# A change to a kernel

A Trainium2 kernel in raw Bass. Each change is traced through the code before it is run; then its result is given, and at the end why.

## The inputs

From the reference program:

~~~python
kernel_name = 'mk_adj_preln_d2_adj_r2_7d0e90'
~~~

The reference program's inputs, by name, type and shape:

~~~text
x: float32 [16, 512, 128]
adj: float32 [512, 512]
L0_gnn_alpha_train: float32 [512]
L0_gnn_w: float32 [128, 128]
L0_gnn_d: float32 [128]
L0_gnn_fc_in_w: float32 [128, 128]
L0_gnn_fc_in_b: float32 [128]
L1_gnn_Wc: float32 [128, 128]
L1_gnn_bc: float32 [128]
L1_gnn_g1: float32 [128]
L1_gnn_be1: float32 [128]
L1_gnn_Wq: float32 [128, 128]
L1_gnn_Wk: float32 [128, 128]
L1_gnn_Wv: float32 [128, 128]
L1_gnn_Wo: float32 [128, 128]
L1_gnn_bo: float32 [128]
L1_gnn_g2: float32 [128]
L1_gnn_be2: float32 [128]
L1_gnn_W1: float32 [128, 256]
L1_gnn_b1: float32 [256]
L1_gnn_W2: float32 [256, 128]
L1_gnn_b2: float32 [128]
L1_gnn_g3: float32 [128]
L1_gnn_be3: float32 [128]
~~~

## The kernel

This version passes the check below. Parts that the changes do not touch are left out, as marked.

~~~python
from contextlib import ExitStack
from math import comb
import concourse.bass as bass
from concourse import mybir
F32 = mybir.dt.float32
F32R = mybir.dt.float32r
BF16 = mybir.dt.bfloat16
ALU = mybir.AluOpType
ACT = mybir.ActivationFunctionType
AX = mybir.AxisListType
BATCH, N, D = 16, 512, 128
P = 128
NT = N // P
STEPS = 8
DT = 1.0 / STEPS
HEADS = 4
HD = D // HEADS
HID = 2 * D
HT = HID // P
EPS = 1e-5
GROUP = 3
MASKED = 1e30
TINY = 1e-15
UNITS = NT * HEADS
assert (STEPS + 1) == GROUP * GROUP and BATCH % 2 == 0
def at_least(eng, semaphore, value):
    if isinstance(value, int) and value <= 0:
        return
    eng.wait_ge(semaphore, value)
def rounds(eng, body, first_full, after_full, last):
    for r in range(first_full):
        body(r, r % 2, r // 2)
    with eng.Fori(first_full // 2, after_full // 2) as half:
        body(2 * half, 0, half)
        body(2 * half + 1, 1, half)
    for r in range(after_full, last):
        body(r, r % 2, r // 2)
def within(r, low, high):
    return low <= r <= high if isinstance(r, int) else True
class Shared:
    pass
def two_layers(nc, x, adj, alpha, w, d, fc_w, fc_b, Wc, bc, g1, be1, Wq, Wk, Wv, Wo, bo, g2, be2, W1, b1, W2, b2,
# ... lines 43 to 45 left out
    with ExitStack() as whole:
        def tensor(ctx, name, shape, dt=F32):
            return ctx.enter_context(nc.sbuf_tensor(name, shape, dt))
        def sem(name):
            return whole.enter_context(nc.semaphore(name))
        psum = [whole.enter_context(nc.psum_tensor(f"bank{i}", [P, N], F32)) for i in range(8)]
# ... lines 52 to 93 left out
def y_moments(dve, one, y, b, dve_waited):
    at_least(dve, one.mv_ready, b)
    for t in range(NT):
        last = dve.bn_stats(one.stats[:, t, :], y[:, bass.ds(b * N + t * D, D)])
    last.then_inc(one.stats_ready, 1)
    dve.wait_ge(one.stats_ready, b + 1)
    at_least(dve, one.scales, 2 * b)
    dve.sem_inc(dve_waited, 1)
    for t in range(NT):
        last = dve.bn_aggr(one.mv[:, t, :], one.stats[:, t, :])
    last.then_inc(one.mv_ready, 1)
def inverse_root(pool, b, mv, mv_ready, var_eps, rstd, pool_step, used_sem, used, exponent, pool_waited):
    pool.wait_ge(mv_ready, b + 1)
    at_least(pool, pool_step, 2 * b)
    at_least(pool, used_sem, used)
    pool.sem_inc(pool_waited, 1)
    pool.tensor_scalar(var_eps[:, :], mv[:, :, 1], EPS, None, ALU.add).then_inc(pool_step, 1)
    pool.wait_ge(pool_step, 2 * b + 1)
    pool.tensor_tensor(out=rstd[:, :], in0=var_eps[:, :], in1=exponent[:, :], op=ALU.pow).then_inc(pool_step, 1)
def h_scales(pool, one, b, s, exponent, pool_waited):
    inverse_root(pool, b, one.mv, one.mv_ready, one.var_eps, one.rstd[s], one.pool_step, one.h_ready, NT * (b - 1),
                 exponent, pool_waited)
    pool.wait_ge(one.pool_step, 2 * b + 2)
    pool.tensor_tensor(out=one.mean_rstd[:, :], in0=one.mv[:, :, 0], in1=one.rstd[s][:, :],
                       op=ALU.mult).then_inc(one.scales, 1)
    pool.wait_ge(one.scales, 2 * b + 1)
    pool.tensor_tensor(out=one.shift[s][:, :], in0=one.mean_rstd[:, :], in1=one.minus_one[:, :],
                       op=ALU.mult).then_inc(one.scales, 1)
def normalise(act, one, y, b, s, t, used_sem):
    if t == 0:
        act.wait_ge(one.scales, 2 * b + 2)
        at_least(act, used_sem, b - 1)
    act.activation(one.h[s][:, t, :], y[:, bass.ds(b * N + t * D, D)], ACT.Relu,
                   scale=one.rstd[s][:, t:t + 1], bias=one.shift[s][:, t:t + 1]).then_inc(one.h_ready, 1)
def layer0(nc, whole, tensor, sem, psum, x_dram, adj, alpha, w, d, fc_w, fc_b, rows, weights, mlp, one,
           y, adjT, mask, ident, ones, exponent, two_over_lam, waited):
    dve_waited, pool_waited = waited
    with ExitStack() as ctx:
        def sb(name, shape, dt=F32):
            return tensor(ctx, name, shape, dt)
# ... lines 134 to 149 left out
        W = powers[:, 1, 0:D]
        B = sb("B", [P, GROUP, GROUP, D])
        B_parts = [sb(f"B_{part}", [P, GROUP, GROUP, D], F32R) for part in ("hi", "lo")]
        U = sb("U", [P, NT, STEPS + 1])
# ... lines 154 to 157 left out
        S = sb("S", [P, NT, N])
# ... lines 159 to 251 left out
        SQ_BANK = psum[7]
        def FW(k):
            return psum[4 + k // NT][:, k % NT * D:(k % NT + 1) * D] if k < STEPS else SQ_BANK[:, D:2 * D]
        def products(left, right):
            (left_hi, left_lo), (right_hi, right_lo) = left, right
            return (left_hi, right_hi), (left_hi, right_lo), (left_lo, right_hi)
        ident_tiles = ident[:, :].unsqueeze(1).broadcast_to([P, NT, D])
        n_B = sum(STEPS - j for j in range(STEPS))
        def diagonal_of(tile):
            a = tile[:, :, 0:D]
            step = list(map(list, a.ap))
            step[1][0] += D
            return bass.AP(tensor=a.tensor, offset=a.offset, ap=step)
        with nc.Block() as block:
            @block.sync
            def _(sp):
# ... lines 268 to 276 left out
                def load_layer1_weights():
                    for n, row in enumerate(rows):
                        sp.dma_start(one.row_in[:, n, :], row.rearrange("(o d) -> o d", o=1)
                                     ).then_inc(one.rows_loaded, 16)
                    for tile, source in zip((one.Wcs, one.Wqs, one.Wks, one.Wvs, one.Wos), weights):
                        sp.dma_start(tile[:, :], source).then_inc(one.weights_loaded, 16)
                    W1, W2, b1 = mlp
                    sp.dma_start(one.W1s[:, :], W1).then_inc(one.mlp_loaded, 16)
                    sp.dma_start(one.W2s[:, :, :], W2.rearrange("(j p) d -> p j d", p=P)).then_inc(one.mlp_loaded, 16)
                    sp.dma_start(one.b1s[:, :], b1.rearrange("(j p) -> p j", p=P),
                                 allow_slow_non_contiguous=True).then_inc(one.mlp_loaded, 16)
                def load_x(b, s, half):
                    at_least(sp, x0_ready, b - 1)
                    at_least(sp, x_bias_ready, b - 1)
                    sp.dma_start(x_in[s][:, :, :], x_dram[:, bass.ds(b, 1), :, :].rearrange("p b t d -> p (b t) d")
                                 ).then_inc(x_loaded[s], 16)
                    if isinstance(b, int) and b == 1:
                        load_layer1_weights()
                rounds(sp, load_x, 2, BATCH, BATCH)
            @block.gpsimd
            def _(pool):
# ... lines 298 to 304 left out
                def scales(b, s):
# ... lines 306 to 318 left out
                    pool.tensor_scalar(shift_ln[s][:, :], mean_rstd[s][:, :], -1.0, None,
                                       ALU.mult).then_inc(ln_pool, 1)
                def round_(r, s, half):
                    if within(r, 0, BATCH - 2):
                        scales(r + 1, 1 - s)
                    b = r
                    pool.wait_ge(bias_ready, 1)
                    at_least(pool, y_ready, NT * (b - 1))
                    pool.tensor_tensor(out=x_bias[s][:, :, :], in0=x_in[s][:, :, :], in1=bias[:, :, :],
                                       op=ALU.add).then_inc(x_bias_ready, 1)
# ... lines 329 to 334 left out
            def _(pe):
# ... lines 336 to 371 left out
                def U_columns(g):
                    op, first, n_cols = ((P2T, 0, 2), (P3T, 1, 3), (P3T, 4, 2))[g]
                    pe.wait_ge(U_ready, g + 2)
                    for nt in range(NT):
                        for k in range(NT):
                            last = pe.matmul(psum[6 if g == 0 else 0][:, 4 * nt:4 * nt + n_cols],
                                             op[:, k, nt * P:(nt + 1) * P], U[:, k, first:first + n_cols],
                                             start=k == 0, stop=k == NT - 1)
                    last.then_inc(U_psum, 1)
# ... lines 381 to 387 left out
                def bias_rows():
                    pe.wait_ge(U_ready, GROUP + 2)
                    pe.wait_ge(beta_ready, STEPS + 1)
                    for nt in range(NT):
                        pe.transpose(psum[1][0:STEPS + 1, nt * P:(nt + 1) * P], U[:, nt, :], ident[:, :])
                    pe.transpose(psum[2][0:STEPS + 1, 0:D], beta[:, :], ident[:, :]).then_inc(rows_psum, 1)
                def bias_part():
                    pe.wait_ge(rows_ready, 2)
                    for nt in range(NT):
                        last = pe.matmul(psum[3][:, nt * D:(nt + 1) * D], U_rows[:, nt * P:(nt + 1) * P],
                                         beta_rows[:, :], start=True, stop=True)
                    last.then_inc(bias_psum, 1)
                pe.wait_ge(B_step, STEPS + 1 + n_B)
                def square(r, s, mt):
                    if mt == 0:
                        pe.wait_ge(trace_step, 3 * r + 1)
                    else:
                        pe.wait_ge(square_ready, NT * r + mt)
                    for k in range(NT):
                        last = pe.matmul(SQ_BANK[:, :], Sq[s][:, k, mt * P:(mt + 1) * P], Sq[s][:, k, :],
                                         start=k == 0, stop=k == NT - 1)
                    last.then_inc(square_psum, 1)
                def node_product(bank, s, power_parts):
                    for k in range(NT):
                        for n, (x, p) in enumerate(products(x0_parts[s], power_parts)):
                            last = pe.matmul(bank[:, :], x[:, k, :], p[:, k, :], start=k == 0 and n == 0,
                                             stop=k == NT - 1 and n == 2)
                    return last
                def eigenvalue():
# ... lines 417 to 429 left out
                    pe.matmul(psum[4][:, NT:NT + 2], ones[:, :], quotient[:, :], start=True,
                              stop=True).then_inc(quotient_psum, 1)
                def round_(r, s, half):
                    enters, leaves, squares = within(r, 0, BATCH - 1), within(r, 1, BATCH), within(r, 0, BATCH - 1)
                    if isinstance(r, int) and r == 1:
                        pe.wait_ge(B_lo_ready, 1)
# ... lines 436 to 450 left out
                    if squares:
                        pe.wait_ge(trace_part_ready, r + 1)
                        pe.matmul(SQ_BANK[:, 0:1], ones[:, :], trace_part[:, :], start=True,
                                  stop=True).then_inc(trace_psum, 1)
                    if enters:
                        pe.wait_ge(x0_ready, r + 1)
                        at_least(pe, T_lo_ready[0], r)
# ... lines 458 to 480 left out
                    if first:
                        bias_rows()
                        pe.wait_ge(PT_lo_ready, 2)
                    if enters:
                        at_least(pe, T_lo_ready[2], r)
                        node_product(psum[6], s, P2T_parts).then_inc(T_psum[2], 1)
# ... lines 487 to 501 left out
            def _(act):
# ... lines 503 to 513 left out
                def enter(b, s):
                    act.wait_ge(ln_pool, 4 * b + 4)
                    at_least(act, T_psum[2], b - 1)
                    at_least(act, x0_lo_ready, b - 1)
                    for t in range(NT):
                        last = act.activation(x0[s][:, t, :], x_in[s][:, t, :], ACT.Relu,
                                              scale=rstd[s][:, t:t + 1], bias=shift_ln[s][:, t:t + 1])
                    last.then_inc(x0_ready, 1)
                    act.wait_ge(x0_ready, b + 1)
                    act.activation(x0_parts[s][0][:, :, :], x0[s][:, :, :], ACT.Copy).then_inc(x0_hi_ready, 1)
# ... lines 524 to 532 left out
                def T_hi(m, b, s):
                    act.wait_ge(T_psum[m], b + 1)
                    act.activation(T_parts[s][m][0][:, :], psum[4 + m][:, :], ACT.Copy).then_inc(T_hi_ready[m], 1)
                def square_out(r, s, mt):
                    act.wait_ge(square_psum, NT * r + mt + 1)
                    if mt == 0:
                        act.wait_ge(trace_step, 3 * r + 3)
                    act.activation(Sq[1 - s][:, mt, :], SQ_BANK[:, :], ACT.Copy,
                                   scale=trace_inv2[:, 0:1]).then_inc(square_ready, 1)
                def round_(r, s, half):
                    enters, leaves, squares = within(r, 0, BATCH - 1), within(r, 1, BATCH), within(r, 0, BATCH - 1)
                    if leaves:
                        for nt in range(NT):
                            act.wait_ge(C_psum, NT * (r - 1) + nt + 1)
                            act.activation(C2[:, nt, :], psum[nt][:, 2 * D:3 * D], ACT.Copy).then_inc(C2_ready, 1)
                    if enters:
                        T_hi(0, r, s)
                        T_hi(1, r, s)
# ... lines 551 to 558 left out
                    if within(r, 0, BATCH - 2):
                        enter(r + 1, 1 - s)
                    if enters:
                        T_hi(2, r, s)
                    if squares:
# ... lines 564 to 572 left out
            def _(dve):
# ... lines 574 to 618 left out
                dve.tensor_scalar(mask[:, :, :], A[:, :, :], 0.0, MASKED, ALU.is_le, ALU.mult).then_inc(S_ready, 1)
                def x_moments(b, s, half):
                    dve.wait_ge(x_loaded[s], 16 * (half + 1))
                    at_least(dve, mv_ready, b)
                    for t in range(NT):
                        last = dve.bn_stats(stats[:, t, :], x_in[s][:, t, :])
                    last.then_inc(stats_ready, 1)
                    dve.wait_ge(stats_ready, b + 1)
                    at_least(dve, ln_pool, 4 * (b - 1))
                    dve.sem_inc(dve_waited, 1)
                    for t in range(NT):
                        last = dve.bn_aggr(mv[s][:, t, :], stats[:, t, :])
                    last.then_inc(mv_ready, 1)
# ... lines 632 to 665 left out
                def x0_lo(b, s):
                    dve.wait_ge(x0_hi_ready, b + 1)
                    dve.tensor_tensor(out=x0_parts[s][1][:, :, :], in0=x0[s][:, :, :],
                                      in1=x0_parts[s][0][:, :, :].bitcast(F32), op=ALU.subtract
                                      ).then_inc(x0_lo_ready, 1)
                def T_lo(m, b, s):
                    dve.wait_ge(T_hi_ready[m], b + 1)
                    dve.tensor_tensor(out=T_parts[s][m][1][:, :], in0=psum[4 + m][:, :],
                                      in1=T_parts[s][m][0][:, :].bitcast(F32), op=ALU.subtract
                                      ).then_inc(T_lo_ready[m], 1)
                def eigenvalue():
                    dve.tensor_reduce(v[:, :], Sq[0][:, :, :].bitcast(F32), AX.X, ALU.add).then_inc(v_ready, 1)
                    dve.wait_ge(Sv_psum, 1)
                    dve.tensor_copy(Sv[:, :], psum[4][:, 0:NT]).then_inc(Sv_step, 1)
                    dve.wait_ge(Sv_step, 1)
                    dve.tensor_tensor_reduce(scratch4[:, :], v[:, :], Sv[:, :], 1.0, 0.0, ALU.mult, ALU.add,
                                             quotient[:, 0:1]).then_inc(Sv_step, 1)
                    dve.wait_ge(Sv_step, 2)
                    dve.tensor_tensor_reduce(scratch4[:, :], v[:, :], v[:, :], 1.0, 0.0, ALU.mult, ALU.add,
                                             quotient[:, 1:2]).then_inc(Sv_step, 1)
                    for c, bank in enumerate((psum[5], psum[6], psum[7])):
                        cols = min(N, ROWS * D - c * N)
                        dve.wait_ge(one.rows_spread, c + 1)
                        dve.tensor_copy(one.bc_all[:, :, :].rearrange("p r d -> p (r d)")[:, c * N:c * N + cols],
                                        bank[:, 0:cols]).then_inc(one.rows_copied, 1)
                    dve.wait_ge(quotient_psum, 1)
                    dve.tensor_scalar(quotient_all[:, :], psum[4][:, NT:NT + 2], TINY, None, ALU.max).then_inc(lam_step, 1)
                    dve.wait_ge(lam_step, 1)
                    dve.reciprocal(den_inv[:, :], quotient_all[:, 1:2]).then_inc(lam_step, 1)
                    dve.wait_ge(lam_step, 2)
                    dve.tensor_scalar(lam[:, :], quotient_all[:, 0:1], den_inv[:, 0:1], 1e-8, ALU.mult,
                                      ALU.add).then_inc(lam_step, 1)
                    dve.wait_ge(lam_step, 3)
                    dve.reciprocal(lam_inv[:, :], lam[:, :]).then_inc(lam_step, 1)
                    dve.wait_ge(lam_step, 4)
                    dve.tensor_scalar(two_over_lam[:, :], lam_inv[:, :], 2.0, None, ALU.mult).then_inc(lam_step, 1)
                    dve.wait_ge(lam_step, 5)
                    dve.tensor_scalar(adjT[:, :, :], adjT[:, :, :], two_over_lam[:, 0:1], None,
                                      ALU.mult).then_inc(lam_step, 1)
                    dve.wait_ge(lam_step, 6)
                    for t in range(NT):
                        own = adjT[:, t, t * P:(t + 1) * P]
                        last = dve.tensor_tensor(out=own, in0=own, in1=ident[:, :], op=ALU.subtract)
                    last.then_inc(lam_step, 1)
                    for b in range(2):
                        y_moments(dve, one, y, b, dve_waited)
                def round_(r, s, half):
                    enters, leaves, squares = within(r, 0, BATCH - 1), within(r, 1, BATCH), within(r, 0, BATCH - 1)
                    if isinstance(r, int) and r == BATCH:
                        eigenvalue()
                    if squares:
                        dve.wait_ge(trace_psum, r + 1)
                        dve.tensor_scalar(trace[:, :], SQ_BANK[:, 0:1], TINY, None, ALU.max).then_inc(trace_step, 1)
                        dve.wait_ge(trace_step, 3 * r + 1)
                        dve.reciprocal(trace_inv[:, :], trace[:, :]).then_inc(trace_step, 1)
                        dve.wait_ge(trace_step, 3 * r + 2)
                        at_least(dve, square_ready, NT * r)
                        dve.tensor_tensor(out=trace_inv2[:, :], in0=trace_inv[:, :], in1=trace_inv[:, :],
                                          op=ALU.mult).then_inc(trace_step, 1)
                    if enters:
                        T_lo(0, r, s)
                        T_lo(1, r, s)
                    if isinstance(r, int) and r == 0:
                        U_out(1)
                        U_out(2)
                        bias_rows_out()
                    if within(r, 0, BATCH - 2):
                        x_moments(r + 1, 1 - s, half + s)
                    if enters:
                        T_lo(2, r, s)
                    if within(r, 0, BATCH - 2):
                        x0_lo(r + 1, 1 - s)
                    if isinstance(r, int) and r == 0:
                        bias_and_B_out()
                    if leaves:
                        dve.wait_ge(x_bias_ready, r)
                        for nt in range(NT):
                            dve.wait_ge(Y0_psum, NT * (r - 1) + nt + 1)
                            dve.tensor_tensor(out=y[:, bass.ds((r - 1) * N + nt * D, D)], in0=psum[nt][:, 0:D],
                                              in1=x_bias[1 - s][:, nt, :], op=ALU.add).then_inc(y_ready, 1)
                    if squares:
                        dve.wait_ge(square_ready, NT * (r + 1))
                        dve.tensor_tensor_reduce(diagonal[:, :, :], diagonal_of(Sq[1 - s]).bitcast(F32), ident_tiles, 1.0, 0.0,
                                                 ALU.mult, ALU.add, trace_part[:, :]).then_inc(trace_part_ready, 1)
                def U_out(g):
                    first, n_cols = ((2, 2), (4, 3), (7, 2))[g]
                    bank = psum[6 if g == 0 else 0][:, 0:4 * NT]
                    dve.wait_ge(U_psum, g + 1)
                    dve.tensor_copy(U[:, :, first:first + n_cols],
                                    bank.rearrange("p (t c) -> p t c", c=4)[:, :, 0:n_cols]
                                    ).then_inc(U_ready, 1)
                def bias_rows_out():
                    dve.wait_ge(rows_psum, 1)
                    dve.tensor_copy(U_rows[:, :], psum[1][0:STEPS + 1, :]).then_inc(rows_ready, 1)
                    dve.tensor_copy(beta_rows[:, :], psum[2][0:STEPS + 1, 0:D]).then_inc(rows_ready, 1)
                def bias_and_B_out():
                    dve.wait_ge(B_hi_ready, 1)
                    dve.tensor_tensor(out=B_parts[1][:, :, :, :], in0=B[:, :, :, :],
                                      in1=B_parts[0][:, :, :, :].bitcast(F32), op=ALU.subtract).then_inc(B_lo_ready, 1)
                    dve.wait_ge(bias_psum, 1)
                    dve.tensor_copy(bias[:, :, :].rearrange("p t d -> p (t d)"), psum[3][:, :]).then_inc(bias_ready, 1)
                for n, (whole_power, parts) in enumerate(((PT, PT_parts), (P2T, P2T_parts))):
                    dve.wait_ge(PT_hi_ready, n + 1)
                    dve.wait_ge((P2_psum, P3_psum)[n], NT)
                    dve.tensor_tensor(out=parts[1][:, :, :], in0=whole_power[:, :, :],
                                      in1=parts[0][:, :, :].bitcast(F32), op=ALU.subtract).then_inc(PT_lo_ready, 1)
                    if n == 0:
                        x0_lo(0, 0)
                        U_out(0)
                rounds(dve, round_, 2, BATCH - 2, BATCH + 1)
AT_X1, AT_X1T, AT_X1T_OUT, AT_K, AT_Q, AT_K_HI, AT_Q_HI, AT_K_LO, AT_Q_LO = 1, 2, 2, 4, 5, 5, 6, 6, 7
AT_V, AT_V_OUT = 13, 14
AT_CONV, AT_CONV_OUT, AT_Z, AT_Z_OUT, AT_Z_MOMENTS, AT_Z_STD = 5, 9, 10, 11, 12, 14
AT_Y_MOMENTS, AT_H = 9, 12
AT_RINV, AT_SPREAD, AT_SPREAD_OUT, AT_O, AT_PROJ, AT_Z2, AT_Z2_MOMENTS, AT_Z2_STD = 0, 2, 3, 8, 10, 11, 13, 15
TURN_LAG = 3
VALUES_LAG = 8
DVE_COPIES = (0, 1, 2, 7, 15)
RING = 8
TURNED = 8
STACKS = 4
ROWS = 9
def copied(by_dve, batch, unit):
    mine = [u for u in range(UNITS) if (u in DVE_COPIES) == by_dve]
    return len(mine) * batch + sum(u <= unit for u in mine)
def layer1(nc, whole, tensor, sem, psum, one, out_dram, y, adjT, mask, ident, ones, exponent, two_over_lam, waited):
    dve_waited, pool_waited = waited
    Lnorm = adjT
    x2 = tensor(whole, "x2", [P, BATCH * N])
    bc_all = one.bc_all
    h = one.h
    Wcs, Wqs, Wks, Wvs, Wos, W1s, W2s, b1s = (one.Wcs, one.Wqs, one.Wks, one.Wvs, one.Wos, one.W1s, one.W2s,
                                              one.b1s)
    h_ready = one.h_ready
    BC, G1, BE1, BO, G2, BE2, B2, G3, BE3 = range(ROWS)
    def all_tiles(row):
        return bc_all[:, row:row + 1, :].broadcast_to([P, NT, D])
    def flat(t):
        return t[:, :, :].rearrange("p t d -> p (t d)")
    with ExitStack() as ctx:
        def sb(name, shape, dt=F32):
            return tensor(ctx, name, shape, dt)
        stats_b, stats_c = (sb(f"stats_{n}", [P, NT, 6]) for n in "bc")
        mv_b, mv_c = (sb(f"mv_{n}", [P, NT, 2]) for n in "bc")
        ve_b, ve_c = (sb(f"ve_{n}", [P, NT]) for n in "bc")
        rstd_b, rstd_c = (sb(f"rstd_{n}", [P, NT]) for n in "bc")
        convT = sb("convT", [P, N])
        z = sb("z", [P, NT, D])
        z_std = sb("z_std", [P, NT, D])
        z2_std = sb("z2_std", [P, NT, D])
        z_gain = sb("z_gain", [P, NT, D])
        z_norm = sb("z_norm", [P, NT, D])
        x1 = [sb(f"x1_{i}", [P, NT, D]) for i in range(2)]
        x1_bo = [sb(f"x1_bo{i}", [P, NT, D]) for i in range(2)]
        x1T = sb("x1T", [P, N])
        q_parts, k_parts = (sb(n, [P, 2, N], F32R) for n in ("q_parts", "k_parts"))
        q_hi, q_lo, k_hi, k_lo = q_parts[:, 0, :], q_parts[:, 1, :], k_parts[:, 0, :], k_parts[:, 1, :]
        bounce = [[nc.dram_tensor(f"bounce_{n}{i}", (2, P, N), F32, kind="Internal").ap() for i in range(2)]
                  for n in "qk"]
        q_stack = [sb(f"q_stack{i}", [P, HEADS, N], F32R) for i in range(2)]
        k_stack = [sb(f"k_stack{i}", [P, HEADS, N], F32R) for i in range(2)]
        v = [sb(f"v_{i}", [P, NT, D]) for i in range(2)]
        prob = [sb(f"prob{i}", [P, N]) for i in range(RING)]
        low = sb("low", [P, TURNED])
        probT = [sb(f"probT{i}", [P, NT, P]) for i in range(TURNED)]
        row_sums = [sb(f"row_sums{i}", [P, UNITS]) for i in range(2)]
        sums_inv = sb("sums_inv", [P, UNITS])
        rinv = sb("rinv", [P, UNITS * HD])
        spread = sb("spread", [P, N])
        oT = sb("oT", [P, N])
        z2 = sb("z2", [P, NT, D])
        z2_gain = sb("z2_gain", [P, NT, D])
        z_std_ready, z_gain_ready, z_norm_ready, z2_std_ready, z2_gain_ready, sums_inv_ready = (
            sem(n) for n in ("z_std_ready", "z_gain_ready", "z_norm_ready", "z2_std_ready",
                             "z2_gain_ready", "sums_inv_ready"))
        conv_psum, conv_ready = sem("conv_psum"), sem("conv_ready")
        z_psum, z_ready, b_stats, b_mv, b_pool, x1_ready, x1_bo_ready = (
            sem(n) for n in ("z_psum", "z_ready", "b_stats", "b_mv", "b_pool", "x1_ready", "x1_bo_ready"))
        x1T_psum, x1T_ready = sem("x1T_psum"), sem("x1T_ready")
        q_psum, q_hi_ready, q_lo_ready = sem("q_psum"), sem("q_hi_ready"), sem("q_lo_ready")
        k_psum, k_hi_ready, k_lo_ready = sem("k_psum"), sem("k_hi_ready"), sem("k_lo_ready")
        v_psum, v_copied = sem("v_psum"), sem("v_copied")
        q_written, k_written = ([sem(f"{n}_written{i}") for i in range(2)] for n in "qk")
        stacked = [sem(f"stacked{i}") for i in range(2)]
        scores_psum, masked, exp_done, turned_psum = (
            sem(n) for n in ("scores_psum", "masked", "exp_done", "turned_psum"))
        copied_act, copied_dve = sem("copied_act"), sem("copied_dve")
        o_psum, rinv_ready, spread_psum, spread_ready, oT_ready = (
            sem(n) for n in ("o_psum", "rinv_ready", "spread_psum", "spread_ready", "oT_ready"))
        proj_psum, z2_ready, c_stats, c_mv, c_pool, x2_ready = (
            sem(n) for n in ("proj_psum", "z2_ready", "c_stats", "c_mv", "c_pool", "x2_ready"))
        A_BANK, B_BANK = psum[4], psum[5]
        STACK_DMAS = 2 * STACKS * 16
        def parts(r):
            return within(r, 0, BATCH - 1), within(r, 1, BATCH), within(r, 2, BATCH + 1)
        def copy_wait(eng, batch, unit):
            by_dve = unit in DVE_COPIES
            at_least(eng, copied_dve if by_dve else copied_act, copied(by_dve, batch, unit))
        with nc.Block() as block:
            @block.sync
            def _(sp):
                def stack(p, s, half):
                    for n, (tile, ready, parts_of, written) in enumerate((
                            (k_stack, k_lo_ready, k_parts, k_written), (q_stack, q_lo_ready, q_parts, q_written))):
                        sp.wait_ge(ready, p + 1)
                        sp.dma_start(bounce[n][s].rearrange("a p n -> p a n"), parts_of[:, :, :].bitcast(F32)
                                     ).then_inc(written[s], 16)
                        sp.wait_ge(written[s], 16 * (half + 1))
                        for j, part in enumerate(((0, 1, 0, 1), (0, 0, 1, 1))[n]):
                            sp.dma_start(tile[s][j * HD:(j + 1) * HD, :, :].bitcast(F32),
                                         bounce[n][s][part, :, :].rearrange("(h d) n -> d h n", h=HEADS)
                                         ).then_inc(stacked[s], 16)
                rounds(sp, stack, 2, BATCH, BATCH)
            @block.gpsimd
            def _(pool):
                def root(b, mv, mv_sem, ve, rstd, pool_sem, used_sem, used):
                    inverse_root(pool, b, mv, mv_sem, ve, rstd, pool_sem, used_sem, used, exponent, pool_waited)
                def norm_z(b):
                    pool.wait_ge(z_std_ready, b + 1)
                    pool.tensor_tensor(out=z_gain[:, :, :], in0=z_std[:, :, :], in1=all_tiles(G1),
                                       op=ALU.mult).then_inc(z_gain_ready, 1)
                    pool.wait_ge(z_gain_ready, b + 1)
                    at_least(pool, x1_ready, b)
                    pool.tensor_tensor(out=z_norm[:, :, :], in0=z_gain[:, :, :], in1=all_tiles(BE1),
                                       op=ALU.add).then_inc(z_norm_ready, 1)
                def z_root(b):
                    root(b, mv_b, b_mv, ve_b, rstd_b, b_pool, z_std_ready, b)
                def round_(r, s, half):
                    enters, attends, leaves = parts(r)
                    e = r - 2
                    if within(r, 0, BATCH - 3):
                        h_scales(pool, one, r + 2, s, exponent, pool_waited)
                    if enters:
                        pool.wait_ge(x1_ready, r + 1)
                        at_least(pool, z2_ready, r - 1)
                        pool.tensor_tensor(out=x1_bo[s][:, :, :], in0=x1[s][:, :, :], in1=all_tiles(BO),
                                           op=ALU.add).then_inc(x1_bo_ready, 1)
                    if within(r, 0, BATCH - 2):
                        z_root(r + 1)
                    if leaves:
                        root(e, mv_c, c_mv, ve_c, rstd_c, c_pool, z2_std_ready, e)
                    if within(r, 0, BATCH - 2):
                        norm_z(r + 1)
                    if leaves:
                        pool.wait_ge(z2_std_ready, e + 1)
                        pool.tensor_tensor(out=z2_gain[:, :, :], in0=z2_std[:, :, :], in1=all_tiles(G2),
                                           op=ALU.mult).then_inc(z2_gain_ready, 1)
                        pool.wait_ge(z2_gain_ready, e + 1)
                        pool.tensor_tensor(out=x2[:, bass.ds(e * N, N)].rearrange("p (t d) -> p t d", d=D),
                                           in0=z2_gain[:, :, :], in1=all_tiles(BE2), op=ALU.add
                                           ).then_inc(x2_ready, 1)
                z_root(0)
                norm_z(0)
                rounds(pool, round_, 2, BATCH - 2, BATCH + 2)
            @block.tensor
            def _(pe):
                pe.wait_ge(one.weights_loaded, 16 * 5)
                def scores(a, s, u, half):
                    if u == 0:
                        pe.wait_ge(stacked[s], STACK_DMAS * half)
                    at_least(pe, masked, UNITS * a + u - 1)
                    t, head = divmod(u, HEADS)
                    pe.matmul(psum[u % 2][:, :], q_stack[s][:, head, t * P:(t + 1) * P], k_stack[s][:, head, :],
                              start=True, stop=True).then_inc(scores_psum, 1)
                def turn(batch, u):
                    pe.wait_ge(exp_done, UNITS * batch + u + 1)
                    if isinstance(batch, int) and batch == 0 and u < 2:
                        pass
                    elif u < 2:
                        copy_wait(pe, batch - 1, u - 2 + UNITS)
                    else:
                        copy_wait(pe, batch, u - 2)
                    for mt in range(NT):
                        last = pe.transpose(psum[2 + u % 2][:, mt * P:(mt + 1) * P],
                                            prob[u % RING][:, mt * P:(mt + 1) * P], ident[:, :])
                    last.then_inc(turned_psum, 1)
                def values(batch, s, t, mt):
                    if mt == 0:
                        tile_units = range(HEADS * t, HEADS * (t + 1))
                        for by_dve in (False, True):
                            mine = [u for u in tile_units if (u in DVE_COPIES) == by_dve]
                            if mine:
                                copy_wait(pe, batch, mine[-1])
                        if t == 0:
                            pe.wait_ge(v_copied, batch + 1)
                            at_least(pe, oT_ready, batch - 1)
                            pe.wait_ge(k_lo_ready, min(batch + 2, BATCH) if isinstance(batch, int) else batch + 2)
                    for head in range(HEADS):
                        rows = slice(head * HD, (head + 1) * HD)
                        last = pe.matmul(psum[6 + s][rows, t * P:(t + 1) * P], v[s][:, mt, rows],
                                         probT[(HEADS * t + head) % TURNED][:, mt, :],
                                         start=mt == 0, stop=mt == NT - 1, skip_group_check=True)
                    if mt == NT - 1:
                        last.then_inc(o_psum, 1)
                def conv(b, s, k):
                    pe.wait_ge(h_ready, NT * b + k + 1)
                    if k == 0:
                        at_least(pe, x1T_ready, b)
                    last = pe.matmul(A_BANK[:, :], h[s][:, k, :], Lnorm[:, k, :], start=k == 0, stop=k == NT - 1)
                    if k == NT - 1:
                        last.then_inc(conv_psum, 1)
                def conv_weights(b):
                    pe.wait_ge(conv_ready, b + 1)
                    for t in range(NT):
                        last = pe.matmul(A_BANK[:, t * D:(t + 1) * D], convT[:, t * P:(t + 1) * P], Wcs[:, :],
                                         start=True, stop=True)
                    last.then_inc(z_psum, 1)
                def round_(r, s, half):
                    enters, attends, leaves = parts(r)
                    a, e = r - 1, r - 2
                    for u in range(UNITS):
                        if attends:
                            scores(a, 1 - s, u, half + s)
                        if u < VALUES_LAG and leaves:
                            values(e, s, (u + UNITS - VALUES_LAG) // HEADS, u % HEADS)
                        if u >= VALUES_LAG and attends:
                            values(a, 1 - s, (u - VALUES_LAG) // HEADS, u % HEADS)
                        if u >= TURN_LAG and attends:
                            turn(a, u - TURN_LAG)
                        if u < TURN_LAG and leaves:
                            turn(e, u - TURN_LAG + UNITS)
                        if u == AT_X1T and enters:
                            pe.wait_ge(x1_ready, r + 1)
                            for t in range(NT):
                                last = pe.transpose(A_BANK[:, t * P:(t + 1) * P], x1[s][:, t, :], ident[:, :])
                            last.then_inc(x1T_psum, 1)
                        if u == AT_SPREAD and leaves:
                            pe.wait_ge(rinv_ready, e + 1)
                            pe.wait_ge(v_copied, min(r, BATCH) if isinstance(r, int) else r)
                            for t in range(NT):
                                last = pe.transpose(B_BANK[:, t * P:(t + 1) * P], rinv[:, t * P:(t + 1) * P],
                                                    ident[:, :])
                            last.then_inc(spread_psum, 1)
                        if u == AT_K and enters:
                            pe.wait_ge(x1T_ready, r + 1)
                            at_least(pe, oT_ready, r - 2)
                            pe.matmul(psum[7 - s][:, :], Wks[:, :], x1T[:, :], start=True, stop=True
                                      ).then_inc(k_psum, 1)
                        if u == AT_Q and enters:
                            at_least(pe, v_copied, r)
                            at_least(pe, spread_ready, r - 1)
                            pe.matmul(B_BANK[:, :], Wqs[:, :], x1T[:, :], start=True, stop=True).then_inc(q_psum, 1)
                        if AT_CONV <= u < AT_CONV + NT and within(r, 0, BATCH - 2):
                            conv(r + 1, 1 - s, u - AT_CONV)
                        if u == AT_PROJ and leaves:
                            pe.wait_ge(oT_ready, e + 1)
                            pe.wait_ge(q_lo_ready,
                                       min(r + 1, BATCH) if isinstance(r, int) else r + 1)
                            for t in range(NT):
                                last = pe.matmul(B_BANK[:, t * D:(t + 1) * D], oT[:, t * P:(t + 1) * P],
                                                 Wos[:, :], start=True, stop=True)
                            last.then_inc(proj_psum, 1)
                        if u == AT_Z and within(r, 0, BATCH - 2):
                            conv_weights(r + 1)
                        if u == AT_V and enters:
                            pe.wait_ge(q_lo_ready, r + 1)
                            at_least(pe, z2_ready, r - 1)
                            for t in range(NT):
                                last = pe.matmul(B_BANK[:, t * D:(t + 1) * D], x1T[:, t * P:(t + 1) * P],
                                                 Wvs[:, :], start=True, stop=True)
                            last.then_inc(v_psum, 1)
                for k in range(NT):
                    conv(0, 0, k)
                conv_weights(0)
                rounds(pe, round_, 2, BATCH - 2, BATCH + 2)
            @block.scalar
            def _(act):
                def copy_turned(batch, u):
                    act.wait_ge(turned_psum, UNITS * batch + u + 1)
                    act.activation(probT[u % TURNED][:, :, :].rearrange("p t n -> p (t n)"), psum[2 + u % 2][:, :],
                                   ACT.Copy).then_inc(copied_act, 1)
                def conv_out(b):
                    act.wait_ge(conv_psum, b + 1)
                    act.activation(convT[:, :], A_BANK[:, :], ACT.Copy).then_inc(conv_ready, 1)
                def round_(r, s, half):
                    enters, attends, leaves = parts(r)
                    a, e = r - 1, r - 2
                    for u in range(UNITS):
                        if attends:
                            if u == 0:
                                at_least(act, rinv_ready, a - 1)
                            act.wait_ge(masked, UNITS * a + u + 1)
                            act.activation(prob[u % RING][:, :], prob[u % RING][:, :], ACT.Exp,
                                           bias=low[:, u % TURNED:u % TURNED + 1], scale=-1.0,
                                           accum_out=row_sums[1 - s][:, u:u + 1]).then_inc(exp_done, 1)
                        x = (u - TURN_LAG) % UNITS
                        if x not in DVE_COPIES:
                            if u < TURN_LAG and leaves:
                                copy_turned(e, x)
                            if u >= TURN_LAG and attends:
                                copy_turned(a, x)
                        if u == AT_X1T_OUT and enters:
                            act.wait_ge(x1T_psum, r + 1)
                            at_least(act, v_psum, r)
                            act.activation(x1T[:, :], A_BANK[:, :], ACT.Copy).then_inc(x1T_ready, 1)
                        if u == AT_K_HI and enters:
                            act.wait_ge(k_psum, r + 1)
                            if not (isinstance(r, int) and r == 0):
                                act.wait_ge(k_written[1 - s], 16 * (half + s))
                            act.activation(k_hi, psum[7 - s][:, :], ACT.Copy).then_inc(k_hi_ready, 1)
                        if u == AT_Q_HI and enters:
                            act.wait_ge(q_psum, r + 1)
                            if not (isinstance(r, int) and r == 0):
                                act.wait_ge(q_written[1 - s], 16 * (half + s))
                            act.activation(q_hi, B_BANK[:, :], ACT.Copy,
                                           scale=-float(HD) ** -0.5).then_inc(q_hi_ready, 1)
                        if AT_H <= u < AT_H + NT and within(r, 0, BATCH - 3):
                            normalise(act, one, y, r + 2, s, u - AT_H, x1_ready)
                        if u == AT_V_OUT and enters:
                            act.wait_ge(v_psum, r + 1)
                            act.activation(flat(v[s]), B_BANK[:, :], ACT.Copy).then_inc(v_copied, 1)
                        if u == AT_SPREAD_OUT and leaves:
                            act.wait_ge(spread_psum, e + 1)
                            at_least(act, oT_ready, e)
                            act.activation(spread[:, :], B_BANK[:, :], ACT.Copy).then_inc(spread_ready, 1)
                        if u == AT_CONV_OUT and within(r, 0, BATCH - 2):
                            conv_out(r + 1)
                conv_out(0)
                rounds(act, round_, 2, BATCH - 2, BATCH + 2)
            @block.vector
            def _(dve):
                def moments(b, source, stats, stats_sem, mv, mv_sem, used_sem):
                    at_least(dve, mv_sem, b)
                    for t in range(NT):
                        last = dve.bn_stats(stats[:, t, :], source(t))
                    last.then_inc(stats_sem, 1)
                    dve.wait_ge(stats_sem, b + 1)
                    at_least(dve, used_sem, b)
                    dve.sem_inc(dve_waited, 1)
                    for t in range(NT):
                        last = dve.bn_aggr(mv[:, t, :], stats[:, t, :])
                    last.then_inc(mv_sem, 1)
                def standardise(out, src, mv, rstd, done):
                    for t in range(NT):
                        last = dve.tensor_scalar(out[:, t, :], src[:, t, :], mv[:, t, 0:1], rstd[:, t:t + 1],
                                                 ALU.subtract, ALU.mult)
                    last.then_inc(done, 1)
                def z_out(b):
                    dve.wait_ge(z_psum, b + 1)
                    at_least(dve, z_std_ready, b)
                    dve.tensor_tensor(out=z[:, :, :], in0=A_BANK[:, :].rearrange("p (t d) -> p t d", d=D),
                                      in1=all_tiles(BC), op=ALU.add).then_inc(z_ready, 1)
                def z_moments(b):
                    dve.wait_ge(z_ready, b + 1)
                    moments(b, lambda t: z[:, t, :], stats_b, b_stats, mv_b, b_mv, z_std_ready)
                def z_standard(b):
                    dve.wait_ge(b_pool, 2 * b + 2)
                    at_least(dve, z_gain_ready, b)
                    standardise(z_std, z, mv_b, rstd_b, z_std_ready)
                def copy_turned(batch, u):
                    dve.wait_ge(turned_psum, UNITS * batch + u + 1)
                    dve.tensor_copy(probT[u % TURNED][:, :, :].rearrange("p t n -> p (t n)"),
                                    psum[2 + u % 2][:, :]).then_inc(copied_dve, 1)
                def round_(r, s, half):
                    enters, attends, leaves = parts(r)
                    a, e = r - 1, r - 2
                    for u in range(UNITS):
                        if attends:
                            dve.wait_ge(scores_psum, UNITS * a + u + 1)
                            at_least(dve, turned_psum, UNITS * a + u + 1 - RING)
                            dve.sem_inc(dve_waited, 1)
                            dve.tensor_tensor_reduce(prob[u % RING][:, :], psum[u % 2][:, :],
                                                     mask[:, u // HEADS, :], 1.0, 3e38, ALU.add, ALU.min,
                                                     low[:, u % TURNED:u % TURNED + 1]).then_inc(masked, 1)
                        x = (u - TURN_LAG) % UNITS
                        if x in DVE_COPIES:
                            if u < TURN_LAG and leaves:
                                copy_turned(e, x)
                            if u >= TURN_LAG and attends:
                                copy_turned(a, x)
                        if u == AT_X1 and enters:
                            dve.wait_ge(z_norm_ready, r + 1)
                            at_least(dve, x1T_psum, r - 1)
# ... lines 1139 to 1141 left out
                        if u == AT_Y_MOMENTS and within(r, 0, BATCH - 3):
                            y_moments(dve, one, y, r + 2, dve_waited)
                        if u == AT_RINV and leaves:
                            dve.wait_ge(exp_done, UNITS * (e + 1))
                            at_least(dve, spread_psum, e)
                            dve.reciprocal(sums_inv[:, :], row_sums[s][:, :]).then_inc(sums_inv_ready, 1)
                            dve.wait_ge(sums_inv_ready, e + 1)
                            dve.tensor_copy(rinv[:, :].rearrange("p (u d) -> p u d", d=HD),
                                            sums_inv[:, :].unsqueeze(2).broadcast_to([P, UNITS, HD])
                                            ).then_inc(rinv_ready, 1)
                        if u == AT_K_LO and enters:
                            dve.wait_ge(k_hi_ready, r + 1)
                            dve.tensor_tensor(out=k_lo, in0=psum[7 - s][:, :], in1=k_hi.bitcast(F32),
                                              op=ALU.subtract).then_inc(k_lo_ready, 1)
                        if u == AT_Q_LO and enters:
                            dve.wait_ge(q_hi_ready, r + 1)
                            dve.scalar_tensor_tensor(out=q_lo, in0=B_BANK[:, :], scalar=-float(HD) ** -0.5,
                                                     in1=q_hi.bitcast(F32), op0=ALU.mult,
                                                     op1=ALU.subtract).then_inc(q_lo_ready, 1)
                        if u == AT_O and leaves:
                            dve.wait_ge(o_psum, NT * (e + 1))
                            dve.wait_ge(spread_ready, e + 1)
# ... lines 1164 to 1166 left out
                        if u == AT_Z_OUT and within(r, 0, BATCH - 2):
                            z_out(r + 1)
                        if u == AT_Z2 and leaves:
                            dve.wait_ge(proj_psum, e + 1)
                            dve.wait_ge(x1_bo_ready, e + 1)
# ... lines 1172 to 1174 left out
                        if u == AT_Z_MOMENTS and within(r, 0, BATCH - 2):
                            z_moments(r + 1)
                        if u == AT_Z2_MOMENTS and leaves:
                            dve.wait_ge(z2_ready, e + 1)
                            moments(e, lambda t: z2[:, t, :], stats_c, c_stats, mv_c, c_mv, z2_std_ready)
                        if u == AT_Z_STD and within(r, 0, BATCH - 2):
                            z_standard(r + 1)
                        if u == AT_Z2_STD and leaves:
                            dve.wait_ge(c_pool, 2 * e + 2)
                            at_least(dve, z2_gain_ready, e)
# ... lines 1185 to 1189 left out
    with ExitStack() as ctx:
        def sb(name, shape, dt=F32):
            return tensor(ctx, name, shape, dt)
# ... lines 1193 to 1210 left out
        with nc.Block() as block:
            @block.sync
            def _(sp):
                def store(b, s, half):
                    sp.wait_ge(result_ready, b + 1)
                    sp.dma_start(out_dram[:, bass.ds(b, 1), :, :].rearrange("p b t d -> p (b t) d"),
                                 result[s][:, :, :]).then_inc(stored[s], 16)
                rounds(sp, store, 2, BATCH, BATCH)
                for s in range(2):
                    sp.wait_ge(stored[s], 16 * (BATCH // 2))
            @block.gpsimd
            def _(pool):
                def tiles(t, b):
                    return t[:, bass.ds(b * N, N)].rearrange("p (t d) -> p t d", d=D)
                def round_(r, s, half):
                    if within(r, 0, BATCH - 1):
                        at_least(pool, z3_ready, r - 1)
                        pool.tensor_tensor(out=x2_b2[s][:, :, :], in0=tiles(x2, r), in1=all_tiles(B2),
                                           op=ALU.add).then_inc(x2_b2_ready, 1)
                    if within(r, 1, BATCH):
                        b = r - 1
                        inverse_root(pool, b, mv3[1 - s], mv3_ready, ve3, rstd3[1 - s], pool3, result_ready, b - 1,
                                     exponent, pool_waited)
                        pool.tensor_tensor(out=y_be3[1 - s][:, :, :], in0=tiles(y, b), in1=all_tiles(BE3),
                                           op=ALU.add).then_inc(y_be3_ready, 1)
                rounds(pool, round_, 2, BATCH, BATCH + 1)
            @block.tensor
            def _(pe):
                pe.wait_ge(one.mlp_loaded, 16 * 3)
                def transpose(b, s):
                    pe.wait_ge(x2_now_ready, b + 1)
                    at_least(pe, x2T_ready, b - 1)
                    for t in range(NT):
                        last = pe.transpose(psum[s][:, t * P:(t + 1) * P], x2_now[s][:, t, :], ident[:, :])
                    last.then_inc(x2T_psum, 1)
                def round_(r, s, half):
                    if within(r, 0, BATCH - 1):
                        pe.wait_ge(x2T_ready, r + 1)
# ... lines 1249 to 1266 left out
            def _(act):
                def fetch(b, s):
                    at_least(act, x2T_psum, b - 1)
                    act.activation(flat(x2_now[s]), x2[:, bass.ds(b * N, N)], ACT.Copy).then_inc(x2_now_ready, 1)
                def transposed_out(b, s):
                    act.wait_ge(x2T_psum, b + 1)
                    act.activation(x2T[s][:, :], psum[s][:, :], ACT.Copy).then_inc(x2T_ready, 1)
                def round_(r, s, half):
                    if within(r, 0, BATCH - 1):
                        for j in range(HT):
                            act.wait_ge(hid_psum, HT * r + j + 1)
                            act.activation(gelu[s][:, j, :], psum[2 + HT * s + j][:, :], ACT.Gelu,
                                           bias=b1s[:, j:j + 1]).then_inc(gelu_ready, 1)
                    if within(r, 0, BATCH - 2):
                        transposed_out(r + 1, 1 - s)
                    if within(r, 0, BATCH - 3):
                        fetch(r + 2, s)
# ... lines 1284 to 1288 left out
            def _(dve):
                def round_(r, s, half):
                    if within(r, 1, BATCH):
                        b = r - 1
# ... lines 1293 to 1307 left out
                    if within(r, 2, BATCH + 1):
# ... lines 1309 to 1321 left out
                        else:
                            at_least(dve, stored[s], 16 * (half - 1))
                        for t in range(NT):
                            last = dve.scalar_tensor_tensor(out=result[s][:, t, :], in0=z3_gain[s][:, t, :],
# ... lines 1326 to 1329 left out
_INS = ["x", "adj", "L0_gnn_alpha_train", "L0_gnn_w", "L0_gnn_d", "L0_gnn_fc_in_w", "L0_gnn_fc_in_b",
# ... lines 1331 to 1333 left out
def kernel(**inputs):
# ... lines 1335 to 1340 left out
    for name in _INS:
        a = _np.ascontiguousarray(inputs[name])
        arrays[f"in_{name}_dram"] = a
        args.append(nc.dram_tensor(f"in_{name}_dram", a.shape, _mybir.dt.from_np(a.dtype), kind="ExternalInput").ap())
    args.append(nc.dram_tensor("out_dram", (BATCH, N, D), _mybir.dt.float32, kind="ExternalOutput").ap())
# ... lines 1346 to 1348 left out
~~~

## The check

Each version is built for the chip and then run in the instruction-level simulator with its race detector on. The run must end, and the outputs must be finite and agree with the reference within bounds. A version can fail by a data race, a semaphore race, a deadlock, NaN or inf, wrong values, a read of memory that it has not written, or a refusal by the build. The simulator fills memory that was never written with NaN and refuses most reads of bytes that still belong to an earlier tile.

## Change 1, to the kernel above

~~~diff
--- before.py
+++ after.py
@@ -778,7 +778,7 @@
 AT_CONV, AT_CONV_OUT, AT_Z, AT_Z_OUT, AT_Z_MOMENTS, AT_Z_STD = 5, 9, 10, 11, 12, 14
 AT_Y_MOMENTS, AT_H = 9, 12
 AT_RINV, AT_SPREAD, AT_SPREAD_OUT, AT_O, AT_PROJ, AT_Z2, AT_Z2_MOMENTS, AT_Z2_STD = 0, 2, 3, 8, 10, 11, 13, 15
-TURN_LAG = 3
+TURN_LAG = 2
 VALUES_LAG = 8
 DVE_COPIES = (0, 1, 2, 7, 15)
 RING = 8
~~~

### Trace

1. One hunk: `TURN_LAG` goes from 3 to 2. It is used in `round_` of layer 1 on three engines. On PE it sets when `turn` runs. On ACT and DVE it sets `x = (u - TURN_LAG) % UNITS`, hence when `copy_turned` runs. Touched: `psum[2]`, `psum[3]`, `probT[0..7]`, `prob`, and semaphores `turned_psum`, `copied_act`, `copied_dve`. No shape or allocation changes.

2. Schedule by hand. At step u >= 2, PE issues `turn(a, u - 2)`: unit 0 at step 2, unit 8 at step 10, unit 13 at step 15. Units 14 and 15 become steps 0 and 1 of the next round through `turn(e, u - TURN_LAG + UNITS)`. ACT and DVE give the same units: x = 14 at u = 0 (ACT), x = 15 at u = 1 (DVE), x = 0, 1, 2 at u = 2, 3, 4 (DVE), x = 7 at u = 9 (DVE). Every unit is still turned and copied once, in order, so the counts of `copied()` hold: 5 per batch on DVE and 11 on ACT.

3. Does a cycle of waits appear? `turn(a, u-2)` waits `exp_done` for unit u-2, made by ACT at step u-2, and the copy of unit u-4, made at step u-2. DVE at u = 1 waits for `turn(e, 15)`, which PE issues in its step 1 before the `AT_X1T` wait on `x1_ready`; that one comes from DVE step 1 after the copy. PE `scores` at u waits, of the masks, only for those of units up to u-2. ACT at u = 2 waits `x1T_psum` from PE step 2. DVE at `AT_O` = 8 needs `o_psum` from PE step 7 and `spread_ready` from ACT step 3. No cycle turns up.

4. PSUM banks 2 and 3: unit u overwrites `psum[2 + u % 2]` after `copy_wait(pe, batch, u - 2)`; units 0 and 1 wait units 14 and 15 of the previous batch. These waits do not depend on the lag. The ring `prob[u % RING]` is rewritten after `turned_psum >= UNITS * a + u + 1 - RING`, the turn of unit u-8, so it is covered too; `low` is covered because that turn waited for the exp.

5. Are the copies in place before `values` reads them? `values(a, .., 0, 0)` at step 8 waits for units 0 to 3, turned by step 5. Tile 3 at step 4 of the next round waits for 12 to 15, turned by step 1. This direction closes with its own `copy_wait` calls.

6. Is `probT` free when it is overwritten? `TURNED = 8`, so unit 8 writes `probT[0]`, which holds unit 0. `values` for tile 0 runs mt = 0, 1, 2, 3 at steps 8, 9, 10, 11, each reading `probT[(HEADS * t + head) % TURNED][:, mt, :]` for all heads. The last read of `probT[0]` is at step 11, slice `[:, 3, :]`.

7. What guards the write? `copy_turned` on ACT waits only `turned_psum >= UNITS * batch + u + 1`. The free-slot condition is implicit: the turn must follow the last `values` on PE, where matmuls complete in program order as the Trainium skill's TensorE page states. With lag 3, unit 8 was turned at step 11, after `values(.., 0, 3)` in the same step. With lag 2 it is turned at step 10, when only mt = 2 has been issued.

8. First case, r = 1, a = 0: PE step 10 raises `turned_psum` to 9. ACT then may write all 512 columns of `probT[0]`. PE step 10 goes on to `conv_weights(2)`, and step 11 issues `scores`, waiting `masked >= 10`, then `values(0, .., 0, 3)`, which reads `probT[0][:, 3, :]` with no wait, since its waits sit under `mt == 0`. The next wait on `copied_act` or `copied_dve` is in `turn(0, 9)`, after that read, and for unit 7. Thus neither write-after-read nor the reverse is ordered.

9. Other places: unit 12 writes `probT[4]` after the turn at step 14, while tile 1, mt = 3, reads it at step 15. Unit 0 of the next batch is turned at step 2 and DVE writes `probT[0]`, while tile 2, mt = 3, is read at step 3. Unit 4 has the same overlap with tile 3 at step 7. Units 9, 10 and 11 are turned at step 11 or later, after the reads, so only the first head of each tile is exposed.

10. Weighing: no deadlock or build refusal shows in the printed lines, and the omitted lines cannot order ACT's printed copy behind a later PE matmul. The unordered pair, ACT write and PE read of `probT[0][:, 3, :]`, exists on every schedule from round 1. Wrong values may follow if the copy lands first, but the race is met first. The forecast is a data race.

Verdict before the run: it fails with a data race (chance of passing: 3 in 100).

### Result

The version failed with a data race.

~~~text
RaceCondition: Single-core race (core 0)
WRITE(probT0) without proper synchronization with prior op READ(probT0) which is PE instruction #2070, but this WRITE is only synchronized with PE instructions through #2064.
Prior Instruction I-2472 :  PE Matmult out=[dt.float32@bank6_set:[[512, 32], [1, 128]]] in=[dt.float32@probT0_set+384:[[512, 128], [1, 128]], dt.float32@v_0_set+384:[[512, 128], [1, 32]]] start_tensor_calc=False stop_tensor_calc=True tile_size=(128, 32) tile_position=(0, 0) 
Current Instruction I-4040 : ACT Activation wait:S[turned_psum]>=9 out=[dt.float32@probT0_set:[[512, 128], [1, 512]]] in=[dt.float32@bank2_set:[[512, 128], [1, 512]], 0, 1, 0] func=ActivationFunctionType.Copy  update:S[copied_act]++1
~~~

## Trying a fix

Steps 7 and 8 found this fault: I-4040 is ACT's `copy_turned` at `turned_psum>=9`; I-2472, PE #2070, reads `probT0_set+384`, or mt = 3, beyond #2064. A repair must put that `values` call before unit 8's turn; step 9's places share the same offset.

~~~diff
--- before.py
+++ after.py
@@ -780,5 +780,5 @@
 AT_RINV, AT_SPREAD, AT_SPREAD_OUT, AT_O, AT_PROJ, AT_Z2, AT_Z2_MOMENTS, AT_Z2_STD = 0, 2, 3, 8, 10, 11, 13, 15
 TURN_LAG = 2
-VALUES_LAG = 8
+VALUES_LAG = 7
 DVE_COPIES = (0, 1, 2, 7, 15)
 RING = 8
@@ -978,7 +978,7 @@
                             scores(a, 1 - s, u, half + s)
                         if u < VALUES_LAG and leaves:
-                            values(e, s, (u + UNITS - VALUES_LAG) // HEADS, u % HEADS)
+                            values(e, s, (u + UNITS - VALUES_LAG) // HEADS, (u + UNITS - VALUES_LAG) % HEADS)
                         if u >= VALUES_LAG and attends:
-                            values(a, 1 - s, (u - VALUES_LAG) // HEADS, u % HEADS)
+                            values(a, 1 - s, (u - VALUES_LAG) // HEADS, (u - VALUES_LAG) % HEADS)
                         if u >= TURN_LAG and attends:
                             turn(a, u - TURN_LAG)
~~~

Tile 0 is read at steps 7 to 10, and `values` precedes unit 8's `turn` in step 10; units 12, 0 and 4 gain the same order. Because 7 is no multiple of `HEADS`, mt now comes from the shifted index. Step 7 newly waits for `k_lo_ready`, which DVE raises at step 6 from work already issued. `values` finishes at step 6 of the next round, before `AT_O`. No cycle shows, so passing is likely. Chance of passing: 93 in 100.

The patched version passed the check.

The pass confirms that shifting `values` with `turn` clears the reported race and builds no deadlock; the patched version was not run on a chip. It cures the fault and keeps `TURN_LAG = 2`. It gives up one step between a tile's last turn and its first `values`. "A repair must put that `values` call before unit 8's turn" is too strong: a wait in `copy_turned` on that read would also do. The three changed lines were tested together.

## Why change 1 failed

The rule comes from the code: `copy_turned` waits for its source alone, so the slot is free only if PE issues the last reader before the turn. That requires `VALUES_LAG + 3 <= TURNED + TURN_LAG`. The original lags met it with equality, and `values` stands before `turn` within a step.

A chip would be at risk too (not run): engines run in parallel and only semaphores order them, so ACT could overwrite data that the matmul has yet to read.

The trace in hindsight. The forecast of a data race was right. Steps 6 to 8 decided it, and they hold against the message. The further overlaps of step 9 (unit 12, and the next batch's units 0 and 4) follow from the same arithmetic but were not reported separately. In the patched version each of those reads falls in the same step as the turn and is issued before it. The failing run settles that the unordered write is met before any wrong value. It did not test the deadlock search of step 3 to the end. The patched version did run to the end with `TURN_LAG = 2`, though with `values` one step earlier.

To carry over. When a lag between pipeline stages changes, recount for each ring slot the step of its last read against the step of the event that releases the next write, above all where the writer waits only for its source and the free slot rests on the reader's issue order.
